# A change to a kernel

A Trainium2 kernel in raw Bass. Each change is traced through the code before it is run; then its result is given, and at the end why.

## The inputs

From the reference program:

~~~python
kernel_name = 'mk_flamingo_gated_d1_seqx_r8_348f5e'
~~~

The reference program's inputs, by name, type and shape:

~~~text
x: float32 [8, 128, 256]
ctx_2048: float32 [8, 128, 256]
g_xattn: float32 [1]
g_ffn: float32 [1]
L0_xattn_ssm_kernel: float32 [16, 256]
L0_xattn_D: float32 [16]
L0_ffn_router_w: float32 [256, 8]
L0_ffn_router_b: float32 [8]
L0_ffn_expert_w: float32 [8, 256, 256]
L0_ffn_expert_b: float32 [8, 256]
L0_ffn_out_w: float32 [256, 256]
L0_ffn_out_b: float32 [256]
~~~

## The kernel

This version passes the check below. Parts that the changes do not touch are left out, as marked.

~~~python
from contextlib import ExitStack
import concourse.bass as bass
from concourse import mybir
F32 = mybir.dt.float32
F32R = mybir.dt.float32r
U32 = mybir.dt.uint32
ALU = mybir.AluOpType
ACT = mybir.ActivationFunctionType
P = 128
HD = 8
HB = HD // 2
EPS = 1e-5
RING = 4
SLOTS = 6
RAW = 4
LOADS = 4
TOEP = ((0, 1), (1, 3), (4, 4), (8, 4), (12, 4))
BY_VECTOR = (0, 13, 18, 23, 28)
FOLDED = (2, 4)
WARM_UP = (12, 1, 6, 1, 5, 5)
SUMS = (16, 18, 19, 21)
ZTS = (27, 29, 30, 31)
ROUTER_SPLIT = 27
X_SCALES, X1_SCALES = 13, 27
ROUTER_REL = 15
WREL = (17, 21, 27)
RAW_SPLITS = (0, 1, 3, 5, 7)
LATE_SUMS = (1, 2, 3, 4)
LATE_ZTS = (10, 10, 12, 12)
LATE_ROUTE = 13
PROJECTION_SPLIT = 6
MIXED = (13, 15, 19, 21, 23, 25, 29)
PROJECTED = 5
def flamingo_kernel(nc, x, ctx_in, g_xattn, g_ffn, ssm_kernel, ssm_d, router_w, router_b, expert_w, expert_b,
                    out_w, out_b, out):
    B, S, L = x.shape
    H = ssm_kernel.shape[0]
    E = expert_w.shape[0]
    C = L // P
    G = 2
    BG = B // G
    CB = C * BG
    ND = HB * HD
    NP = ND + HB
    HX = HD + HB - 1
    BL = B // LOADS
    EP = E // 2
    assert S == P and H * HD == P and L == C * P and C == 2 and E * 4 * L * 4 <= 16 * 2048
    with ExitStack() as stack:
        def sb(name, shape, dt=F32):
            return stack.enter_context(nc.sbuf_tensor(name, shape, dt))
        def sem(name):
            return stack.enter_context(nc.semaphore(name))
        x_t = sb("x_t", [P, B * L])
        ctx_t = sb("ctx_t", [P, B * L])
        q_t = sb("q_t", [P, B * L])
        ctxT_t = sb("ctxT_t", [P, G * H * HX * CB])
        qT_t = sb("qT_t", [P, G * H * HX * CB])
        kv_t = sb("kv_t", [P, SLOTS * CB * NP])
        toep_t = sb("toep_t", [P, H * L])
        zq_t = sb("zq_t", [P, G * CB * HD * P])
        w_hi_t = sb("w_hi_t", [P, C * E * L], F32R)
# ... lines 63 to 72 left out
        obias = sb("obias", [P, L])
        rw_t = sb("rw_t", [P, C * E])
        rwlast = sb("rwlast", [P, E])
        rw_hi = sb("rw_hi", [P, C * E], F32R)
# ... lines 77 to 100 left out
        scratch = nc.dram_tensor("kpad_dram", [H, L + P], F32, kind="Internal").ap()
        xv = x_t[:, :].rearrange("p (b l) -> p b l", b=B)
        cv = ctx_t[:, :].rearrange("p (b l) -> p b l", b=B)
        qv = q_t[:, :].rearrange("p (b l) -> p b l", b=B)
# ... lines 105 to 113 left out
        zT_lo = zT_lo_t[:, :].rearrange("p (b c n) -> p b c n", b=B, c=C)
        raw = ctx_t[:, :].rearrange("p (r c n) -> p r c n", r=RAW, c=C)
        wlast = wlast_t[:, :].rearrange("p (e n) -> p e n", e=E)
        mix = mix_t[:, :].rearrange("p (s n) -> p s n", s=BG)
        taps, kpad = mix_t[0:H, 0:L], mix_t[0:H, L:2 * L + P]
# ... lines 119 to 124 left out
        lgT_sb = qT_t[0:E, 0:BG * P]
        rw = rw_t[:, :].rearrange("p (c n) -> p c n", c=C)
        topiv = topi[:, :].rearrange("p (b e) -> p b e", b=BG)
        tops = top[:, :].rearrange("p (b e) -> p b e", b=BG)
# ... lines 129 to 131 left out
        ring = [stack.enter_context(nc.psum_tensor(f"ring{i}", [P, 512], F32)) for i in range(RING)]
        red = [stack.enter_context(nc.psum_tensor(f"red{i}", [P, 512], F32)) for i in range(2)]
        zbank = stack.enter_context(nc.psum_tensor("zbank", [P, 512], F32))
        obank = stack.enter_context(nc.psum_tensor("obank", [P, 512], F32))
# ... lines 136 to 145 left out
        x_in = [sem(f"x_in{i}") for i in range(LOADS)]
        x_rows_in = [sem(f"x_rows_in{b}") for b in range(B)]
        toeplitz_in = [sem(f"toeplitz_in{i}") for i in range(len(TOEP))]
        router_in = sem("router_in")
        router_bias_in = sem("router_bias_in")
        last_rows_in = sem("last_rows_in")
        weights_in = [sem(f"weights_in{i}") for i in range(E)]
        bias_in = [sem(f"bias_in{i}") for i in range(E)]
# ... lines 154 to 169 left out
        bias_added = sem("bias_added")
        context_transposed = sem("context_transposed")
        queries_transposed = sem("queries_transposed")
        convolved = sem("convolved")
# ... lines 174 to 197 left out
        dve_products_ready = sem("dve_products_ready")
        dve_folded = sem("dve_folded")
        row_stats_ready = sem("row_stats_ready")
        moments_ready = sem("moments_ready")
# ... lines 202 to 210 left out
        tops_copied = sem("tops_copied")
        gap_ready = sem("gap_ready")
        indices_ready = sem("indices_ready")
        gate_pair_ready = sem("gate_pair_ready")
        hits_ready = sem("hits_ready")
        gates_ready = sem("gates_ready")
        mixed_in = sem("mixed_in")
        out_weights_low_ready = sem("out_weights_low_ready")
        mixture_low_ready = sem("mixture_low_ready")
        y_ready = sem("y_ready")
        block = stack.enter_context(nc.Block())
        BLOCKS = [(b, k) for k in range(EP) for b in range(BG)] + [(b, k) for b in range(BG, B) for k in range(EP)]
        def due(schedule, n):
            return [i for i, at in enumerate(schedule) if at == n]
        def added(b, k):
            return 2 * BLOCKS.index((b, k)) + 2
        def rows(src, b0, n):
            return src[b0:b0 + n].rearrange("b s l -> s b l")
        def load(eng, dst, src, done, i):
            eng.dma_start(dst[:, BL * i:BL * (i + 1), :], rows(src, BL * i, BL)).then_inc(done[i], 16)
        def by_channel(src, b):
            return bass.AP(src.tensor, b * S * L, [[L, HD], [HD * L, H], [1, L]])
        def everywhere(src, offset, n):
            return bass.AP(src.tensor, offset, [[0, P], [1, n]])
        def backwards(tensor, width, offset):
            return bass.AP(tensor, offset + P - 1, [[width, P], [P, C], [-1, P]])
        def windows(tensor, g, h):
            return bass.AP(tensor, (g * H + h) * HX * CB, [[G * H * HX * CB, P], [CB, HB], [1, HD * CB]])
        def raw_weights(sp, e):
            if e >= RAW:
                sp.wait_ge(weights_high_ready, e - RAW + 1)
                sp.wait_ge(weights_low_ready, e - RAW + 1)
            sp.dma_start(raw[:, e % RAW], expert_w[e].rearrange("(c p) n -> p c n", c=C)).then_inc(weights_in[e], 16)
        def raw_bias(sp, e):
            sp.wait_ge(weights_in[e], 16)
            sp.dma_start(raw[P - 1:P, e % RAW, 1, :], expert_b[e:e + 1, :]).then_inc(bias_in[e], 16)
        @block.sync
        def _(sp):
            sp.dma_start(taps[:, :], ssm_kernel).then_inc(taps_in, 16)
            sp.dma_start(dcol[:, :], ssm_d.rearrange("(h a) -> h a", a=1)).then_inc(taps_in, 16)
            sp.wait_ge(taps_reversed, 1)
            sp.wait_ge(constants_ready, 1)
            sp.dma_start(scratch, kpad[:, :]).then_inc(scratch_written, 16)
            for i in range(2, LOADS):
                load(sp, cv, ctx_in, context_in, i)
            sp.wait_ge(scratch_written, 16)
            for i, (h, n) in enumerate(TOEP):
                src = bass.AP(scratch.tensor, h * (P + L), [[1, P], [P + L, n], [1, L]])
                sp.dma_start(toep[:, h:h + n, :], src).then_inc(toeplitz_in[i], 16)
            for i in range(2, LOADS):
                load(sp, xn, x, x_in, i)
            for b in range(B):
                sp.dma_start(xv[:, b, :], by_channel(x, b)).then_inc(x_rows_in[b], 16)
            sp.dma_start(wlast, bass.AP(expert_w.tensor, (L - 1) * L,
                                        [[0, P], [L * L, E], [1, L]])).then_inc(last_rows_in, 16)
            sp.dma_start(rw, router_w.rearrange("(c p) n -> p c n", c=C)).then_inc(router_in, 16)
            sp.dma_start(rwlast[:, :], everywhere(router_w, (L - 1) * E, E)).then_inc(router_in, 16)
            sp.dma_start(obias[:, :], everywhere(out_b, 0, L)).then_inc(out_bias_in, 16)
            sp.dma_start(ow, out_w.rearrange("(c p) n -> p c n", c=C)).then_inc(out_weights_in, 16)
            sp.wait_ge(router_in, 32)
            sp.dma_start(rw_t[P - 1:P, E:2 * E], router_b.rearrange("(a n) -> a n", a=1)).then_inc(router_bias_in, 16)
            sp.wait_ge(context_transposed, B // BL)
            for e in range(RAW):
                raw_weights(sp, e)
            for e in range(RAW):
                raw_bias(sp, e)
            raw_weights(sp, RAW)
            for e in range(RAW + 1, E):
                raw_weights(sp, e)
                raw_bias(sp, e - 1)
            raw_bias(sp, E - 1)
            for b in range(B):
                sp.wait_ge(y_ready, b + 1)
                sp.dma_start(by_channel(out, b), xv[:, b, :]).then_inc(results_out, 16)
            sp.wait_ge(results_out, 16 * B)
        def by_vector(n):
            return n in BY_VECTOR
        def products(eng, n, done):
            g, h = divmod(n, H)
            if n % H < 2:
                eng.wait_ge(context_evacuated, 4 * (g + 1))
            if n >= SLOTS:
                eng.wait_ge(convolved, n - SLOTS + 1)
            head = ctxT[:, g, h].rearrange("p i a -> p (i a)")
            dst = kv[:, n % SLOTS].rearrange("p n a -> p (n a)")
            eng.tensor_tensor(dst[:, 0:ND * CB].rearrange("p (d i) -> p d i", d=HB),
                              head[:, 0:HD * CB].unsqueeze(1).to_broadcast([P, HB, HD * CB]), windows(ctxT_t, g, h),
                              ALU.mult)
            eng.tensor_tensor(dst[:, ND * CB:NP * CB], head[:, 0:HB * CB], head[:, HB * CB:HD * CB],
                              ALU.mult).then_inc(done, 1)
        def fold(eng, g, i, done):
            eng.wait_ge(read_out, (g + 1) * H)
            terms = zq[:, g].rearrange("p i n a -> p i (n a)")
            eng.tensor_tensor(terms[:, i], terms[:, i], terms[:, HB + i], ALU.add).then_inc(done, 1)
        @block.gpsimd
        def _(pool):
            def inverse_std(n):
                pool.tensor_tensor(rstd[:, BG * n:BG * (n + 1)], vareps[:, BG * n:BG * (n + 1)], neghalf[:, :],
                                   ALU.pow).then_inc(inverse_std_ready, 1)
            def scales(n):
                own = slice(BG * n, BG * (n + 1))
                pool.wait_ge(squares_ready, BG * n)
                pool.tensor_scalar(vareps[:, own], sumsq[:, own], 1.0 / L, EPS, ALU.mult,
                                   ALU.add).then_inc(variances_ready, 1)
                pool.wait_ge(variances_ready, n)
                inverse_std(n)
                pool.wait_ge(inverse_std_ready, n + 1)
                scale = rstd[:, own]
                if n == 1:
                    pool.wait_ge(tanh_ready, 1)
                    scale = qscale[:, own]
                    pool.tensor_scalar(scale, rstd[:, own], tgains[:, 0:1], None,
                                       ALU.mult).then_inc(late_query_scales_ready, 1)
                    pool.wait_ge(late_query_scales_ready, 1)
                pool.tensor_tensor(shift[:, own], negmean[:, own], scale, ALU.mult).then_inc(shifts_ready, 1)
            def relative(e):
                if e == 0:
                    pool.wait_ge(last_rows_in, 16)
                pool.wait_ge(bias_in[e], 16)
                r = e % RAW
                pool.tensor_tensor(raw[:, r, 0, :], raw[:, r, 0, :], wlast[:, e, :], ALU.subtract)
                pool.tensor_tensor(raw[0:P - 1, r, 1, :], raw[0:P - 1, r, 1, :], wlast[0:P - 1, e, :],
                                   ALU.subtract).then_inc(weights_relative, 1)
            def weights_low(e):
                pool.wait_ge(weights_high_ready, e + 1)
                pool.tensor_tensor(w_lo[:, :, e, :], raw[:, e % RAW], w_hi[:, :, e, :].bitcast(F32),
                                   ALU.subtract).then_inc(weights_low_ready, 1)
            pool.memset(kpad[:, L:L + P], 0.0).then_inc(constants_ready, 1)
            pool.memset(ident[:, :], 0.0).then_inc(zeroed, 1)
            pool.wait_ge(zeroed, 1)
            pool.affine_select(out=ident[:, :], in_=ident[:, :], compare_op=ALU.not_equal, fill=1.0, base=0,
                               pattern=[[-1, P]], channel_multiplier=1).then_inc(identity_ready, 1)
            pool.memset(neghalf[:, :], -0.5).then_inc(zeroed, 1)
            pool.iota(eids[:, :], pattern=[[1, E]], base=0, channel_multiplier=0,
                      allow_small_or_imprecise_dtypes=True).then_inc(constants_ready, 1)
            pool.wait_ge(zeroed, 2)
            for n in range(2 * H):
                if not by_vector(n):
                    products(pool, n, pool_products_ready)
                if n == 1:
                    pool.wait_ge(first_variances_ready, 1)
                    inverse_std(0)
                if n == X_SCALES:
                    scales(1)
                if n == ROUTER_REL:
                    pool.wait_ge(router_bias_in, 16)
                    pool.tensor_tensor(rw[:, 0], rw[:, 0], rwlast[:, :], ALU.subtract)
                    pool.tensor_tensor(rw[0:P - 1, 1], rw[0:P - 1, 1], rwlast[0:P - 1, :],
                                       ALU.subtract).then_inc(router_relative, 1)
                for i in due(WREL, n):
                    relative(i)
                for i in due(WREL, n - 2):
                    weights_low(i)
                if n == ZTS[0] - 1:
                    pool.wait_ge(queries_transposed, LOADS)
                    pool.memset(qv[:, :, L - 1:L], 1.0).then_inc(ones_ready, 1)
                if n == X1_SCALES:
                    scales(2)
            first = len(WREL)
            relative(first)
            relative(first + 1)
            fold(pool, 1, 2, pool_folded)
            weights_low(first)
            fold(pool, 1, 3, pool_folded)
            weights_low(first + 1)
            relative(first + 2)
            weights_low(first + 2)
            scales(3)
            for e in range(first + 3, E):
                relative(e)
                weights_low(e)
            for b in range(B):
                if b == 0:
                    pool.wait_ge(bias_scaled, 1)
                pool.wait_ge(z_ready, b + 1)
                pool.tensor_tensor(xv[:, b, :], xv[:, b, :], obias[:, :], ALU.add).then_inc(bias_added, 1)
        @block.scalar
        def _(act):
            act.preload_act_table(ACT.Gelu_apprx_tanh)
            for i in range(2):
                load(act, cv, ctx_in, context_in, i)
            for i in range(2):
                load(act, xn, x, x_in, i)
            act.dma_start(gains[:, 0:1], everywhere(g_xattn, 0, 1)).then_inc(gains_in, 16)
            act.dma_start(gains[:, 1:2], everywhere(g_ffn, 0, 1)).then_inc(gains_in, 16)
            def evacuate(dst, banks, ready, g, c, done):
                act.wait_ge(ready, (g + 1) * BG // BL)
                src = banks[c][:, :].rearrange("p (h i b) -> p h i b", h=H, i=HD)
                own = dst[:, g, :, :, BG * c:BG * (c + 1)]
                act.activation(own[:, :, 0:HD], src, ACT.Copy).then_inc(done, 1)
                act.activation(own[:, :, HD:HX], src[:, :, 0:HX - HD], ACT.Copy).then_inc(done, 1)
            def statistics(n):
                b, calls = n % B, n - BG
                if n >= B:
                    act.wait_ge(x1_ready, b + 1)
                elif b % BL == 0:
                    act.wait_ge(x_in[b // BL], 16)
                rows = xv if n >= B else xn
                act.activation(junk[:, 0:L], rows[:, b, :], ACT.Identity, scale=-1.0 / L,
                               accum_out=negmean[:, n:n + 1]).then_inc(means_ready, 1)
                act.wait_ge(means_ready, calls + 1)
                if calls:
                    act.wait_ge(squares_ready, calls)
                act.activation(junk[:, L:2 * L], rows[:, b, :], ACT.Square, bias=negmean[:, n:n + 1],
                               accum_out=sumsq[:, n:n + 1]).then_inc(squares_ready, 1)
            def queries(i):
                act.wait_ge(shifts_ready, 1)
                for b in range(BL * i, BL * (i + 1)):
                    act.activation(backwards(q_t, B * L, b * L), xn[:, b, :].rearrange("p (c n) -> p c n", c=C),
                                   ACT.Identity, scale=qscale[:, b:b + 1],
                                   bias=shift[:, b:b + 1]).then_inc(late_queries_ready, 1)
            def split_weights(e):
                act.wait_ge(weights_relative, e + 1)
                act.activation(w_hi[:, :, e, :], raw[:, e % RAW], ACT.Copy).then_inc(weights_high_ready, 1)
            def projection_high():
                act.wait_ge(out_weights_in, 16)
                act.activation(ow_hi_t[:, :], ow_t[:, :], ACT.Copy).then_inc(out_weights_high_ready, 1)
            def normalise(b):
                if b % BG == 0:
                    act.wait_ge(shifts_ready, 2 + b // BG)
                    act.wait_ge(ones_ready, 1)
                act.activation(qv[:, b, 0:L - 1], xv[:, b, 0:L - 1], ACT.Identity, scale=rstd[:, B + b:B + b + 1],
                               bias=shift[:, B + b:B + b + 1]).then_inc(z_ready, 1)
            def z_high(b):
                act.wait_ge(zT_ready, b + 1)
                act.activation(zT_hi[:, b].rearrange("p c n -> p (c n)"), zbanks[b % 2][:, 0:L],
                               ACT.Copy).then_inc(z_high_ready, 1)
            def route(g):
                act.wait_ge(logits_ready, g + 1)
                act.activation(lgT_sb[:, :], red[0][0:E, :], ACT.Copy).then_inc(logits_evacuated, 1)
            def half_gains():
                act.wait_ge(tanh_ready, 1)
                act.activation(halfg[:, 0:1], tgains[:, 1:2], ACT.Copy, scale=0.5).then_inc(half_gains_ready, 1)
                act.activation(halfg[:, 1:2], tgains[:, 1:2], ACT.Copy, scale=-0.5).then_inc(half_gains_ready, 1)
            def scale_bias():
                act.wait_ge(out_bias_in, 16)
                act.activation(obias[:, :], obias[:, :], ACT.Identity, scale=tgains[:, 1:2]).then_inc(bias_scaled, 1)
            def route_gates(g):
                act.wait_ge(gap_ready, g + 1)
                act.activation(tgap[:, :], gap[:, :], ACT.Tanh, scale=0.5).then_inc(gap_tanh_ready, 1)
                act.wait_ge(gap_tanh_ready, g + 1)
                act.wait_ge(half_gains_ready, 2)
                if g:
                    act.wait_ge(gates_ready, g)
                for k in range(2):
                    act.activation(gate2[:, BG * k:BG * (k + 1)], tgap[:, :], ACT.Identity, scale=halfg[:, k:k + 1],
                                   bias=halfg[:, 0:1]).then_inc(gate_pair_ready, 1)
            def activate(n):
                for e, m in ((0, 1), (1, 1)) if n == len(BLOCKS) - 1 else ((0, 2),):
                    act.wait_ge(experts_ready, n + e + 1)
                    y = ring[(n + e) % RING][:, 0:L * m]
                    act.activation(y, y, ACT.Gelu_apprx_tanh).then_inc(gelu_ready, 1)
            def mixed(b):
                act.wait_ge(mixture_transposed, b + 1)
                if b >= 2:
                    act.wait_ge(projected, b - 1)
                act.activation(mixT_hi[:, b % 2], obank[:, 0:C * P], ACT.Copy).then_inc(mixture_high_ready, 1)
            for c in range(C):
                evacuate(ctxT, red, context_transposed, 0, c, context_evacuated)
            act.wait_ge(gains_in, 32)
            act.activation(tgains[:, :], gains[:, :], ACT.Tanh).then_inc(tanh_ready, 1)
            half_gains()
            for c in range(C):
                evacuate(ctxT, red, context_transposed, 1, c, context_evacuated)
            evacuate(qT, (zbank, obank), queries_transposed, 0, 0, act_queries_evacuated)
            for b in range(BG, B):
                statistics(b)
            for i in range(2, LOADS):
                queries(i)
            for c in range(C):
                evacuate(qT, (zbank, obank), queries_transposed, 1, c, act_queries_evacuated)
            split_weights(0)
            split_weights(1)
            statistics(B)
            statistics(B + 1)
            split_weights(2)
            statistics(B + 2)
            statistics(B + 3)
            normalise(0)
            normalise(1)
            for b in range(BG):
                z_high(b)
                if b + 2 < BG:
                    normalise(b + 2)
            route(0)
            scale_bias()
            projection_high()
            for j, (b, k) in enumerate(BLOCKS):
                activate(j)
                for i in due(LATE_SUMS[1:], j):
                    statistics(B + BG + i + 1)
                for i in due(RAW_SPLITS, j):
                    split_weights(len(WREL) + i)
                if j == 1:
                    route_gates(0)
                    statistics(B + BG)
                if j == LATE_ZTS[0] - 2:
                    normalise(BG)
                    normalise(BG + 1)
                if j == LATE_ZTS[0] - 1:
                    normalise(BG + 2)
                    normalise(BG + 3)
                for i in due(LATE_ZTS, j):
                    z_high(BG + i)
                if j == LATE_ROUTE:
                    route(1)
                if j == LATE_ROUTE + 2:
                    route_gates(1)
                for i in due(MIXED, j):
                    mixed(i)
            act.wait_ge(mixture_transposed, B)
            act.activation(last_mixT[:, 0:P], obank[:, 0:P], ACT.Copy).then_inc(mixture_high_ready, 1)
        @block.tensor
        def _(pe):
            pe.wait_ge(identity_ready, 1)
            def warm_up(n, bank):
                for _ in range(n):
                    pe.transpose(bank[:, 0:P], ident[:, :], ident[:, :])
            def transposed(src, banks, produced, i):
                for c in range(C):
                    for b in range(BL * i, BL * (i + 1)):
                        last = pe.transpose(banks[c][:, :].rearrange("p (n b) -> p n b", b=BG)[:, :, b % BG],
                                            src[:, b, P * c:P * (c + 1)], ident[:, :])
                last.then_inc(produced, 1)
            def context(i):
                pe.wait_ge(context_in[i], 16)
                if i >= 2:
                    pe.wait_ge(context_evacuated, 4)
                transposed(cv, red, context_transposed, i)
            def queries(i):
                if i < 2:
                    pe.wait_ge(first_queries_ready, BL * (i + 1))
                else:
                    pe.wait_ge(late_queries_ready, BL * (i - 1))
                if i >= 2:
                    pe.wait_ge(act_queries_evacuated, 2)
                    pe.wait_ge(dve_queries_evacuated, 2)
                transposed(qv, (zbank, obank), queries_transposed, i)
            def ring_free(n):
                last = n - RING
                if last >= 2 * H:
                    pe.wait_ge(mixed_in, 2 * (last - 2 * H + 1))
                elif last >= 0:
                    pe.wait_ge(read_out, last + 1)
            def convolve(n):
                g, h = divmod(n, H)
                for i, (first, _) in enumerate(TOEP):
                    if n == first:
                        pe.wait_ge(toeplitz_in[i], 16)
                if by_vector(n):
                    pe.wait_ge(dve_products_ready, BY_VECTOR.index(n) + 1)
                else:
                    pe.wait_ge(pool_products_ready, n + 1 - sum(by_vector(m) for m in range(n)))
                ring_free(n)
                y = ring[n % RING][:, 0:NP * CB].rearrange("p (n a) -> p n a", a=CB)
                src = kv[:, n % SLOTS]
                first, second = slice(0, BG), slice(BG, CB)
                within, past = toep[:, h, P:2 * P], toep[:, h, 0:P]
                pe.matmul(y[:, :, first], within, src[:, :, first], start=True, stop=True)
                pe.matmul(y[:, :, second], past, src[:, :, first], start=True, stop=False)
                pe.matmul(y[:, :, second], within, src[:, :, second], start=False, stop=True).then_inc(convolved, 1)
            def sum_channels(b):
                g = b // BG
                if b % BG == 0:
                    pe.wait_ge(read_out, (g + 1) * H)
                if b >= 2:
                    pe.wait_ge(x1_ready, b - 1)
                if b == BG:
                    pe.wait_ge(logits_evacuated, 1)
                if b == BG + 1:
                    pe.wait_ge(indices_ready, 1)
                pe.wait_ge(dve_folded, (2, 4)[g])
                if g:
                    pe.wait_ge(pool_folded, 2)
                slots = [i for i in range(HD) if not HB <= i < HB + FOLDED[g]]
                for c in range(C):
                    for i in slots:
                        last = pe.matmul(red[b % 2][:, P * c:P * (c + 1)], zq[:, g, i, :, BG * c + b % BG], ident[:, :],
                                         is_transpose=True, start=(i == 0), stop=(i == slots[-1]))
                last.then_inc(summed, 1)
            def z_transposed(b):
                pe.wait_ge(z_ready, b + 1)
                if b >= 2:
                    pe.wait_ge(z_low_ready, b - 1)
                if b == BG:
                    pe.wait_ge(gates_ready, 1)
                for c in range(C):
                    last = pe.transpose(zbanks[b % 2][:, P * c:P * (c + 1)], qv[:, b, P * c:P * (c + 1)], ident[:, :])
                last.then_inc(zT_ready, 1)
            def route_logits(g):
                pe.wait_ge(router_split_ready, 2)
                pe.wait_ge(z_low_ready, BG * (g + 1))
                pe.wait_ge(x1_ready, BG * (g + 1))
                own = slice(BG * g, BG * (g + 1))
                for c in range(C):
                    for n, (w, z) in enumerate(((rw_hi, zT_hi), (rw_hi, zT_lo), (rw_lo, zT_hi))):
                        last = pe.matmul(red[0][0:E, :], w[:, E * c:E * (c + 1)], z[:, own, c, :],
                                         start=(c == 0 and n == 0), stop=(c == C - 1 and n == 2))
                last.then_inc(logits_ready, 1)
            def route_rows(g):
                pe.wait_ge(logits_evacuated, g + 1)
                for b in range(BG):
                    last = pe.transpose(red[1][:, E * b:E * (b + 1)], lgT_sb[:, P * b:P * (b + 1)], ident[0:E, 0:E])
                last.then_inc(logit_rows_ready, 1)
            def experts(n, b, k):
                ring_free(2 * H + n)
                h = ring[n % RING]
                if b == 0:
                    pe.wait_ge(weights_low_ready, 2 * k + 2)
                for e, m in ((0, 1), (1, 1)) if n == len(BLOCKS) - 1 else ((0, 2),):
                    if e:
                        h = ring[(n + 1) % RING]
# ... lines 623 to 632 left out
            def mix_transposed(b):
                pe.wait_ge(mixed_in, added(b, EP - 1))
                if b:
                    pe.wait_ge(mixture_low_ready, b)
                else:
                    pe.wait_ge(act_queries_evacuated, LOADS - 1)
                for c in range(C):
                    last = pe.transpose(obank[:, P * c:P * (c + 1)], mix[:, b % BG, P * c:P * (c + 1)], ident[:, :])
                last.then_inc(mixture_transposed, 1)
            def last_mixture():
                pe.wait_ge(mixture_low_ready, B - 1)
                for c in range(C):
                    pe.wait_ge(mixed_in, 2 * len(BLOCKS) + c)
                    pe.transpose((obank, red[1])[c][:, 0:P], mix[:, (B - 1) % BG, P * c:P * (c + 1)],
                                 ident[:, :]).then_inc(mixture_transposed, 1)
                pe.wait_ge(y_ready, B - 1)
                pe.wait_ge(mixture_high_ready, B)
                pe.matmul(zbank[:, 0:L], last_mixT[:, 0:P], ow[:, 0, :], start=True, stop=False)
                pe.wait_ge(mixture_low_ready, B)
                pe.matmul(zbank[:, 0:L], last_mixT[:, P:2 * P], ow[:, 1, :], start=False,
                          stop=True).then_inc(projected, 1)
# ... lines 654 to 670 left out
            for n in range(2 * H):
# ... lines 672 to 677 left out
                if n == 15:
                    queries(3)
                for i in due(SUMS, n):
                    sum_channels(i)
                for i in due(ZTS, n):
                    z_transposed(i)
            route_logits(0)
            for j, (b, k) in enumerate(BLOCKS):
                experts(j, b, k)
                for i in due(LATE_SUMS, j):
                    sum_channels(BG + i)
                for i in due(LATE_ZTS, j):
                    z_transposed(BG + i)
                if j == 0:
# ... lines 692 to 694 left out
                if j == LATE_ROUTE + 1:
                    route_rows(1)
                for i in due(MIXED, j - PROJECTED):
                    project(i)
                for i in due(MIXED, j):
                    mix_transposed(i)
            project(B - 2)
# ... lines 702 to 704 left out
        def _(dve):
            def statistics(b):
                dve.bn_stats(stats[:, 6 * b:6 * (b + 1)], xn[:, b, :]).then_inc(row_stats_ready, 1)
                dve.wait_ge(row_stats_ready, b + 1)
                dve.bn_aggr(mvv[:, b, :], stats[:, 6 * b:6 * (b + 1)]).then_inc(moments_ready, 1)
            def query_scales():
                dve.wait_ge(inverse_std_ready, 1)
                dve.wait_ge(tanh_ready, 1)
                dve.tensor_scalar(qscale[:, 0:BG], rstd[:, 0:BG], tgains[:, 0:1], None,
                                  ALU.mult).then_inc(first_query_scales_ready, 1)
            def evacuate_queries():
                dve.wait_ge(queries_transposed, 2)
                src = obank[:, :].rearrange("p (h i b) -> p h i b", h=H, i=HD)
                own = qT[:, 0, :, :, BG:CB]
                dve.tensor_copy(own[:, :, 0:HD], src).then_inc(dve_queries_evacuated, 1)
                dve.tensor_copy(own[:, :, HD:HX], src[:, :, 0:HX - HD]).then_inc(dve_queries_evacuated, 1)
            def queries(i):
                dve.wait_ge(first_query_scales_ready, 1)
                for b in range(BL * i, BL * (i + 1)):
                    dve.tensor_scalar(backwards(q_t, B * L, b * L), xn[:, b, :].rearrange("p (c n) -> p c n", c=C),
                                      mvv[:, b, 0:1], qscale[:, b:b + 1], ALU.subtract,
                                      ALU.mult).then_inc(first_queries_ready, 1)
            def query_products(n):
                g, h = divmod(n, H)
                if h == 0:
                    dve.wait_ge(act_queries_evacuated, 4 * g + 2)
                    dve.wait_ge(dve_queries_evacuated, 2)
                dve.wait_ge(convolved, n + 1)
                y = ring[n % RING][:, 0:NP * CB]
                pairs = y[:, 0:ND * CB].rearrange("p (d i a) -> p d i a", d=HB, i=HD)
                far = y[:, ND * CB:NP * CB].rearrange("p (i a) -> p i a", i=HB)
                q = qT[:, g, h]
                def terms(first, outer, inner, count):
                    at = (g * HD * P + h + first) * CB
                    return bass.AP(zq_t, at, [[G * CB * HD * P, P], *outer, [inner * CB, count], [1, CB]])
                dve.tensor_tensor(terms(HB * P, [[P * CB, HB]], H, HD), pairs,
                                  windows(qT_t, g, h).rearrange("p d (i a) -> p d i a", i=HD), ALU.mult)
                dve.tensor_tensor(terms(H, [[(P + H) * CB, HB - 1]], H, HD), pairs[:, 1:HB],
                                  q[:, 0:HD].unsqueeze(1).to_broadcast([P, HB - 1, HD, CB]), ALU.mult)
                dve.tensor_tensor(terms(0, [], P + H, HB), far, q[:, HB:HD], ALU.mult)
                dve.tensor_tensor(terms((HB - 1) * P + HB * H, [], H, HB), far, q[:, 0:HB],
                                  ALU.mult).then_inc(read_out, 1)
            def residual(b):
                dve.wait_ge(summed, b + 1)
                dve.wait_ge(x_rows_in[b], 16)
                row = xv[:, b, :].rearrange("p (c n) -> p c n", c=C)
                dve.tensor_tensor(row, backwards(red[b % 2], 512, 0), row, ALU.add).then_inc(x1_ready, 1)
            def z_low(b):
                dve.wait_ge(z_high_ready, b + 1)
                dve.tensor_tensor(zT_lo[:, b].rearrange("p c n -> p (c n)"), zbanks[b % 2][:, 0:L],
                                  zT_hi[:, b].rearrange("p c n -> p (c n)").bitcast(F32),
                                  ALU.subtract).then_inc(z_low_ready, 1)
            def projection_low():
                dve.wait_ge(out_weights_high_ready, 1)
                dve.tensor_tensor(ow_lo_t[:, :], ow_t[:, :], ow_hi_t[:, :].bitcast(F32),
                                  ALU.subtract).then_inc(out_weights_low_ready, 1)
            def mix_low(b):
                dve.wait_ge(mixture_high_ready, b + 1)
                dve.tensor_tensor(mixT_lo[:, b % 2], obank[:, 0:C * P], mixT_hi[:, b % 2].bitcast(F32),
                                  ALU.subtract).then_inc(mixture_low_ready, 1)
            def router_split():
                dve.wait_ge(router_relative, 1)
                dve.tensor_copy(rw_hi[:, :], rw_t[:, :]).then_inc(router_split_ready, 1)
                dve.wait_ge(router_split_ready, 1)
                dve.tensor_tensor(rw_lo[:, :], rw_t[:, :], rw_hi[:, :].bitcast(F32),
                                  ALU.subtract).then_inc(router_split_ready, 1)
            def choose(g):
                dve.wait_ge(logit_rows_ready, g + 1)
                for b in range(BG):
                    dve.max(topv[:, b, :], lgv[:, b, :]).then_inc(tops_ready, 1)
                dve.wait_ge(tops_ready, BG * (g + 1))
                dve.tensor_copy(tops, topv).then_inc(tops_copied, 1)
                dve.wait_ge(tops_copied, g + 1)
                if g:
                    dve.wait_ge(gap_tanh_ready, g)
                dve.tensor_tensor(gap[:, :], topv[:, :, 0], tops[:, :, 1], ALU.subtract).then_inc(gap_ready, 1)
                for b in range(BG):
                    last = dve.max_index(topiv[:, b, :], tops[:, b, :], lgv[:, b, :])
                last.then_inc(indices_ready, 1)
                dve.wait_ge(indices_ready, 3 * g + 1)
                dve.tensor_copy(topfv.rearrange("p k b -> p b k"), topiv[:, :, 0:2]).then_inc(indices_ready, 1)
                dve.wait_ge(indices_ready, 3 * g + 2)
                dve.tensor_tensor(hitv, eids[:, :].unsqueeze(1).unsqueeze(1).to_broadcast([P, 2, BG, E]),
                                  topfv.unsqueeze(3).to_broadcast([P, 2, BG, E]),
                                  ALU.is_equal).then_inc(indices_ready, 1)
            def weigh(g):
                dve.wait_ge(gate_pair_ready, 2 * g + 2)
                dve.wait_ge(indices_ready, 3 * g + 3)
                for k, weighed in enumerate((hitv[:, 0], lesser)):
                    dve.tensor_tensor(weighed, hitv[:, k],
                                      gate2[:, BG * k:BG * (k + 1)].unsqueeze(2).to_broadcast([P, BG, E]),
                                      ALU.mult).then_inc(hits_ready, 1)
                dve.wait_ge(hits_ready, 2 * g + 2)
                dve.tensor_tensor(gates[:, BG * g:BG * (g + 1), :], hitv[:, 0], lesser,
                                  ALU.add).then_inc(gates_ready, 1)
            def accumulate(n, b, k):
                dve.wait_ge(gelu_ready, n + 1)
                if k == 0 and b % BG == 0:
                    dve.wait_ge(gates_ready, b // BG + 1)
                if k == 0 and b >= BG:
                    dve.wait_ge(mixture_transposed, b - BG + 1)
                acc = mix[:, b % BG, :]
                for e in range(2):
                    gate = gates[:, b, 2 * k + e:2 * k + e + 1]
                    if n == len(BLOCKS) - 1 and e == 1:
                        dve.wait_ge(gelu_ready, n + 2)
                        dve.wait_ge(mixed_in, 2 * n + 1)
                        for c in range(C):
                            half = acc[:, P * c:P * (c + 1)]
                            dve.scalar_tensor_tensor(out=half, in0=ring[(n + 1) % RING][:, P * c:P * (c + 1)],
                                                     scalar=gate, in1=half, op0=ALU.mult, op1=ALU.add).then_inc(mixed_in, 1)
                    elif k == 0 and e == 0:
                        dve.tensor_scalar(acc, ring[n % RING][:, 0:L], gate, None, ALU.mult).then_inc(mixed_in, 1)
                    else:
                        dve.wait_ge(mixed_in, 2 * n + 1 if e else added(b, k - 1))
                        dve.scalar_tensor_tensor(out=acc, in0=ring[n % RING][:, L * e:L * (e + 1)], scalar=gate,
                                                 in1=acc, op0=ALU.mult, op1=ALU.add).then_inc(mixed_in, 1)
            def finish(b):
                dve.wait_ge(projected, b + 1)
                dve.wait_ge(bias_added, b + 1)
                dve.tensor_tensor(xv[:, b, :], zbank[:, 0:L], xv[:, b, :], ALU.add).then_inc(y_ready, 1)
            dve.wait_ge(taps_in, 32)
            dve.tensor_copy(kpad[:, 0:L - 1], bass.AP(mix_t, L - 1, [[BG * L, H], [-1, L - 1]]))
            dve.tensor_tensor(kpad[:, L - 1:L], taps[:, 0:1], dcol[:, :], ALU.add).then_inc(taps_reversed, 1)
            for b in range(BG):
                if b % BL == 0:
                    dve.wait_ge(x_in[b // BL], 16)
                statistics(b)
            dve.wait_ge(moments_ready, BG)
            dve.tensor_scalar(vareps[:, 0:BG], mvv[:, :, 1], EPS, None, ALU.add).then_inc(first_variances_ready, 1)
            products(dve, 0, dve_products_ready)
            query_scales()
            queries(0)
            queries(1)
            evacuate_queries()
            for n in range(2 * H):
                if by_vector(n + 3):
                    products(dve, n + 3, dve_products_ready)
                query_products(n)
                if n == H - 1:
                    for i in range(FOLDED[0]):
                        fold(dve, 0, i, dve_folded)
                if n == ROUTER_SPLIT:
                    router_split()
                for i in due(SUMS, n - 1):
                    residual(i)
                for i in due(ZTS, n):
                    z_low(i)
            for i in range(2):
                fold(dve, 1, i, dve_folded)
            choose(0)
            weigh(0)
            for j, (b, k) in enumerate(BLOCKS):
                if j == LATE_SUMS[0]:
                    residual(BG)
                if j == PROJECTION_SPLIT:
                    projection_low()
                for i in due(LATE_SUMS[1:], j):
                    residual(BG + i + 1)
                for i in due(LATE_ZTS, j):
                    z_low(BG + i)
                accumulate(j, b, k)
                if j == LATE_ROUTE + 1:
                    choose(1)
                if j == LATE_ROUTE + 2:
                    weigh(1)
                for i in due(MIXED, j - PROJECTED):
                    finish(i)
                for i in due(MIXED, j):
                    mix_low(i)
            finish(B - 2)
            dve.wait_ge(mixture_transposed, B + 1)
            dve.tensor_copy(last_mixT[:, P:2 * P], red[1][:, 0:P]).then_inc(mixture_low_ready, 1)
            finish(B - 1)
_INS = ["x", "ctx_2048", "g_xattn", "g_ffn", "L0_xattn_ssm_kernel", "L0_xattn_D", "L0_ffn_router_w", "L0_ffn_router_b",
        "L0_ffn_expert_w", "L0_ffn_expert_b", "L0_ffn_out_w", "L0_ffn_out_b"]
def kernel(**inputs):
    import numpy as _np
    import concourse.bacc as _bacc
    from concourse import mybir as _mybir
    from concourse.bass_utils import run_bass_kernel_spmd as _run
    nc = _bacc.Bacc("TRN2", target_bir_lowering=False, num_devices=1)
    arrays, args = {}, []
    for name in _INS:
        a = _np.ascontiguousarray(inputs[name])
        arrays[f"in_{name}"] = a
        args.append(nc.dram_tensor(f"in_{name}", a.shape, _mybir.dt.from_np(a.dtype), kind="ExternalInput").ap())
    shape = inputs["x"].shape
    args.append(nc.dram_tensor("out_0", shape, _mybir.dt.float32, kind="ExternalOutput").ap())
    flamingo_kernel(nc, *args)
    r = _run(nc, [arrays], core_ids=[0])
    return r.results[0]["out_0"]
~~~

## The check

Each version is built for the chip and then run in the instruction-level simulator with its race detector on. The run must end, and the outputs must be finite and agree with the reference within bounds. A version can fail by a data race, a semaphore race, a deadlock, NaN or inf, wrong values, a read of memory that it has not written, or a refusal by the build. The simulator fills memory that was never written with NaN and refuses most reads of bytes that still belong to an earlier tile. The race detector takes semaphore waits and drains, with what follows from them, as order. Queue order serves between TensorE's matmuls and transposes, except in the row-tile case below; on another engine it does not order a compute instruction's write after an earlier compute instruction's read, whatever the distance. It also counts as data races, when nothing orders them, two engines on one PSUM bank and 32-partition quadrant, reads included; two matmuls from different row tiles of one tiling mode into one bank and quadrant; and two Pool instructions in which different Q7 cores both read or both write the same 16 partitions, the cores being counted from each operand's start partition. A wait on an engine's compute instruction covers its earlier compute instructions. Most reads of SBUF or PSUM bytes last written under another tensor's name are refused, padding included.

## Change 1, to the kernel above

~~~diff
--- before.py
+++ after.py
@@ -15,18 +15,19 @@
 RAW = 4
 LOADS = 4
 TOEP = ((0, 1), (1, 3), (4, 4), (8, 4), (12, 4))
-BY_VECTOR = (0, 13, 18, 23, 28)
-FOLDED = (2, 4)
+BY_VECTOR = (0, 9, 14, 19, 24)
+FOLDED = (0, 4)
 WARM_UP = (12, 1, 6, 1, 5, 5)
-SUMS = (16, 18, 19, 21)
-ZTS = (27, 29, 30, 31)
-ROUTER_SPLIT = 27
-X_SCALES, X1_SCALES = 13, 27
+SUMS = (18, 20, 22, 24)
+ZTS = (31, 31, 31, 31)
+ROUTER_SPLIT = 21
+X_SCALES, X1_SCALES = 12, 31
 ROUTER_REL = 15
-WREL = (17, 21, 27)
+WREL = (13, 17, 21)
+EARLY = 3
 RAW_SPLITS = (0, 1, 3, 5, 7)
-LATE_SUMS = (1, 2, 3, 4)
-LATE_ZTS = (10, 10, 12, 12)
+LATE_SUMS = (3, 4, 5, 6)
+LATE_ZTS = (11, 11, 12, 12)
 LATE_ROUTE = 13
 PROJECTION_SPLIT = 6
 MIXED = (13, 15, 19, 21, 23, 25, 29)
@@ -241,6 +242,9 @@
                 sp.wait_ge(weights_high_ready, e - RAW + 1)
                 sp.wait_ge(weights_low_ready, e - RAW + 1)
             sp.dma_start(raw[:, e % RAW], expert_w[e].rearrange("(c p) n -> p c n", c=C)).then_inc(weights_in[e], 16)
+        def last_rows(sp, e, n):
+            src = bass.AP(expert_w.tensor, e * L * L + (L - 1) * L, [[0, P], [L * L, n], [1, L]])
+            sp.dma_start(wlast[:, e:e + n, :], src).then_inc(last_rows_in, 16)
         def raw_bias(sp, e):
             sp.wait_ge(weights_in[e], 16)
             sp.dma_start(raw[P - 1:P, e % RAW, 1, :], expert_b[e:e + 1, :]).then_inc(bias_in[e], 16)
@@ -259,23 +263,25 @@
                 sp.dma_start(toep[:, h:h + n, :], src).then_inc(toeplitz_in[i], 16)
             for i in range(2, LOADS):
                 load(sp, xn, x, x_in, i)
-            for b in range(B):
-                sp.dma_start(xv[:, b, :], by_channel(x, b)).then_inc(x_rows_in[b], 16)
-            sp.dma_start(wlast, bass.AP(expert_w.tensor, (L - 1) * L,
-                                        [[0, P], [L * L, E], [1, L]])).then_inc(last_rows_in, 16)
+            last_rows(sp, 0, EARLY)
             sp.dma_start(rw, router_w.rearrange("(c p) n -> p c n", c=C)).then_inc(router_in, 16)
             sp.dma_start(rwlast[:, :], everywhere(router_w, (L - 1) * E, E)).then_inc(router_in, 16)
+            sp.wait_ge(context_transposed, B // BL)
+            for e in range(EARLY):
+                raw_weights(sp, e)
+            sp.wait_ge(router_in, 32)
+            sp.dma_start(rw_t[P - 1:P, E:2 * E], router_b.rearrange("(a n) -> a n", a=1)).then_inc(router_bias_in, 16)
+            for e in range(EARLY):
+                raw_bias(sp, e)
+            for b in range(BG):
+                sp.dma_start(xv[:, b, :], by_channel(x, b)).then_inc(x_rows_in[b], 16)
+            last_rows(sp, EARLY, E - EARLY)
             sp.dma_start(obias[:, :], everywhere(out_b, 0, L)).then_inc(out_bias_in, 16)
             sp.dma_start(ow, out_w.rearrange("(c p) n -> p c n", c=C)).then_inc(out_weights_in, 16)
-            sp.wait_ge(router_in, 32)
-            sp.dma_start(rw_t[P - 1:P, E:2 * E], router_b.rearrange("(a n) -> a n", a=1)).then_inc(router_bias_in, 16)
-            sp.wait_ge(context_transposed, B // BL)
-            for e in range(RAW):
-                raw_weights(sp, e)
-            for e in range(RAW):
-                raw_bias(sp, e)
-            raw_weights(sp, RAW)
-            for e in range(RAW + 1, E):
+            raw_weights(sp, EARLY)
+            for b in range(BG, B):
+                sp.dma_start(xv[:, b, :], by_channel(x, b)).then_inc(x_rows_in[b], 16)
+            for e in range(EARLY + 1, E):
                 raw_weights(sp, e)
                 raw_bias(sp, e - 1)
             raw_bias(sp, E - 1)
@@ -324,8 +330,7 @@
                     pool.wait_ge(late_query_scales_ready, 1)
                 pool.tensor_tensor(shift[:, own], negmean[:, own], scale, ALU.mult).then_inc(shifts_ready, 1)
             def relative(e):
-                if e == 0:
-                    pool.wait_ge(last_rows_in, 16)
+                pool.wait_ge(last_rows_in, 16 if e < EARLY else 32)
                 pool.wait_ge(bias_in[e], 16)
                 r = e % RAW
                 pool.tensor_tensor(raw[:, r, 0, :], raw[:, r, 0, :], wlast[:, e, :], ALU.subtract)
@@ -477,9 +482,9 @@
                 statistics(b)
             for i in range(2, LOADS):
                 queries(i)
+            split_weights(0)
             for c in range(C):
                 evacuate(qT, (zbank, obank), queries_transposed, 1, c, act_queries_evacuated)
-            split_weights(0)
             split_weights(1)
             statistics(B)
             statistics(B + 1)
@@ -579,8 +584,8 @@
                     pe.wait_ge(logits_evacuated, 1)
                 if b == BG + 1:
                     pe.wait_ge(indices_ready, 1)
-                pe.wait_ge(dve_folded, (2, 4)[g])
                 if g:
+                    pe.wait_ge(dve_folded, 2)
                     pe.wait_ge(pool_folded, 2)
                 slots = [i for i in range(HD) if not HB <= i < HB + FOLDED[g]]
                 for c in range(C):
@@ -841,19 +846,16 @@
                 if by_vector(n + 3):
                     products(dve, n + 3, dve_products_ready)
                 query_products(n)
-                if n == H - 1:
-                    for i in range(FOLDED[0]):
-                        fold(dve, 0, i, dve_folded)
                 if n == ROUTER_SPLIT:
                     router_split()
                 for i in due(SUMS, n - 1):
                     residual(i)
                 for i in due(ZTS, n):
                     z_low(i)
-            for i in range(2):
-                fold(dve, 1, i, dve_folded)
+            fold(dve, 1, 0, dve_folded)
             choose(0)
             weigh(0)
+            fold(dve, 1, 1, dve_folded)
             for j, (b, k) in enumerate(BLOCKS):
                 if j == LATE_SUMS[0]:
                     residual(BG)
~~~

### Trace

1. The diff, hunk by hunk.
 - Constants: new `BY_VECTOR`, `FOLDED = (0, 4)`, `SUMS`, `ZTS`, `ROUTER_SPLIT`, `X_SCALES`/`X1_SCALES`, `WREL`, `EARLY = 3`, `LATE_SUMS = (3, 4, 5, 6)` and `LATE_ZTS`. These move work on `kv`, `red`, `zbanks`, `raw` and `rw`.
 - New helper `last_rows`: DMA of `wlast[:, e:e + n, :]`, increments `last_rows_in`.
 - SP queue: expert weights 0 to 2 come earlier, `x_rows_in` loads are split into two halves, and `wlast` comes in two DMAs.
 - `relative`: waits `last_rows_in` for 16 or 32.
 - ACT: `split_weights(0)` moves ahead of the second query evacuation.
 - PE: the `dve_folded` wait is now 2, and only for g = 1.
 - DVE: folds of group 0 removed, `fold(dve, 1, 1, ...)` moved after `weigh(0)`.

2. Vector products. `if by_vector(n + 3)` issues products 9, 14, 19, 24 at n = 6, 11, 16, 21. Product 9 waits `convolved` for 9 - 6 + 1 = 4, and convolutions up to 6 precede. Product 19 has n % H = 3 and takes no context wait; product 14 waits for 9 and 24 for 19, all below the iteration reached. `convolve` counts with `BY_VECTOR.index(n) + 1`, so the values 1 to 5 match. Nothing stalls here.

3. Folding. For g = 0, `not HB <= i < HB + FOLDED[g]` excludes the empty range 4 to 4, so all eight slots of `zq` are summed. The wait `read_out` for 16 remains, so every term is written. For g = 1, slots 0 to 3 are summed, with folds 0, 1 by DVE and 2, 3 by Pool. `dve_folded` now reaches only 2, which is exactly the new wait. The counts agree.

4. Group 0 sums. PE issues them at n = 18, 20, 22, 24; `due(SUMS, n - 1)` gives residuals at n = 19, 21, 23, 25. `sum_channels(2)` waits `x1_ready` for 1, produced at 19, and sum 3 waits for 2, produced at 21. The bank `red[b % 2]` is thereby free. All four z transposes now come at n = 31. `z_transposed(2)` waits `z_low_ready` 1, and DVE runs `z_low(0)` at n = 31 after `query_products(31)`, whose convolution PE issued first. The chain closes.

5. ACT order. `split_weights(0)` waits `weights_relative` 1, from Pool after product 13. Does Pool need anything later on ACT? `scales(1)` at n = 12 waits `squares_ready` 4, already given by `statistics(4..7)`. Product 13 waits `convolved` 8, which needs only group 0. Then `relative(0)` waits `bias_in[0]`; SP reaches that after `context_transposed` 4 and `router_in` 32. No cycle appears. `weights_low(0)` at n = 15 waits `weights_high_ready` 1, given by this split.

6. The `raw` slots alias `ctx_t`. SP still waits `context_transposed` 4 before the first raw DMA, and `raw_weights(4)` keeps its waits for split and low of expert 0. Expert 3 uses slot 3, and its bias follows `raw_weights(sp, 4)`; Pool does `relative(3)` after its loop, when experts 0 to 2 are done. Those lines close the aliasing question.

7. `last_rows_in`: is 16 a proof that rows 0 to 2 landed? `last_rows(sp, 0, EARLY)` and `last_rows(sp, EARLY, E - EARLY)` share the semaphore. Between them SP waits on `context_transposed`, `router_in` and `weights_in`, never on `last_rows_in`, and Pool's wait does not gate SP. The Trainium skill's DMA page says completion is not FIFO per issuing engine, and that two DMAs in flight on one semaphore can fill the count with the later one's early engine completions. So it is open whether `pool.wait_ge(last_rows_in, 16 ...)` can be met by a mixture. That is a possible semaphore race. The first DMA is three rows on 128 partitions, and several transfers stand between.

8. `LATE_SUMS` moved from (1, 2, 3, 4) to (3, 4, 5, 6). Which consumers follow the constant, and which do not? PE: `sum_channels(4)` after `experts(3)`. DVE: `if j == LATE_SUMS[0]: residual(BG)`, so at j = 3, before `accumulate(3)`. ACT: `due(LATE_SUMS[1:], j)` puts `statistics(13..15)` at j = 4, 5, 6. But the first one is literal: `if j == 1: route_gates(0); statistics(B + BG)`, and the diff does not touch it.

9. Run that part by hand, B = 8, BG = 4.
 - ACT j = 0: `activate(0)`, `gelu_ready` 1. j = 1: `activate(1)`, `gelu_ready` 2; a split; `route_gates(0)`; then `statistics(12)`. There b = 4 and `act.wait_ge(x1_ready, b + 1)` asks for 5.
 - `x1_ready` is incremented only in `residual`. Group 0 gives 4. The fifth is `residual(4)`, on DVE at j = 3.
 - DVE: `weigh(0)` gets its gates, `fold(1, 1)` runs, `accumulate(0)` passes at `gelu_ready` 1, `accumulate(1)` at 2. `accumulate(2)` asks `dve.wait_ge(gelu_ready, n + 1)`, that is 3.
 - `gelu_ready` 3 comes from `activate(2)`, at ACT j = 2, behind the `x1_ready` wait.

10. Does another path release it? Only `activate` increments `gelu_ready`, one per block here, and `due(...)` supplies no earlier residual. PE can even finish `sum_channels(4)`: `experts(3)` needs `read_out` 32, `dve_folded` reaches 2. But `residual(4)` sits behind `accumulate(2)` in DVE's program order, and the Trainium skill gives ACT and DVE strict FIFO queues. In the earlier version `residual(BG)` came at j = 1, ahead of `accumulate(1)`, so this cycle did not exist. Part of `experts` and the lines at PE j == 0 are left out, but they lie on neither edge of the cycle.

11. Remaining places. `ROUTER_SPLIT = 21` waits `router_relative`, from Pool at n = 15, without a cycle. The `xv` loads for b = 4 to 7 come before any of their residuals, each with its own semaphore.

12. Weighing. ACT waits for `x1_ready` 5 before `activate(2)`, while DVE waits for `gelu_ready` 3 before `residual(4)`; this holds on every schedule. The shared `last_rows_in` is a lesser, earlier but only possible fault, and it is the rival forecast. The expected outcome is that the run never ends, stuck in the expert loop.

Verdict before the run: it deadlocks (chance of passing: 3 in 100).

### Result

The version deadlocked.

~~~text
DeadlockException: Deadlock detected!
simulate(): machine quiescent with 13 timeline(s) still parked — deadlock:
  Core 0: DVE waits for ACT, ACT waits for DVE.
  Core 0: DVE is stuck at I-1586 (TensorScalarPtr, kernel.py:822): gelu_ready (Sem184) is 2 and must be >= 3. ACT I-444 (Activation, kernel.py:467) would add 1, but comes 3 instructions after I-439, where ACT is stuck; 30 more instructions would add to it.
  Core 0: ACT is stuck at I-439 (Activation, kernel.py:414): x1_ready (Sem196) is 4 and must be >= 5. DVE I-1591 (TensorTensor, kernel.py:756) would add 1, but comes 3 instructions after I-1586, where DVE is stuck; 3 more instructions would add to it.
  Core 0: PE is stuck at I-971 (EventSemaphore, just 
~~~

## Trying a fix

Steps 8 to 10 found it: ACT, at `x1_ready` 4 of 5, blocks DVE, at `gelu_ready` 2 of 3; PE's line is cut. `statistics(B + BG)` must follow `LATE_SUMS[0]`. `RAW_SPLITS` must likewise trail `statistics(15)`, and step 7's shared `last_rows_in` gets an SP wait.

~~~diff
--- before.py
+++ after.py
@@ -26,5 +26,5 @@
 WREL = (13, 17, 21)
 EARLY = 3
-RAW_SPLITS = (0, 1, 3, 5, 7)
+RAW_SPLITS = (0, 1, 3, 6, 7)
 LATE_SUMS = (3, 4, 5, 6)
 LATE_ZTS = (11, 11, 12, 12)
@@ -276,4 +276,5 @@
             for b in range(BG):
                 sp.dma_start(xv[:, b, :], by_channel(x, b)).then_inc(x_rows_in[b], 16)
+            sp.wait_ge(last_rows_in, 16)
             last_rows(sp, EARLY, E - EARLY)
             sp.dma_start(obias[:, :], everywhere(out_b, 0, L)).then_inc(out_bias_in, 16)
@@ -509,4 +510,5 @@
                 if j == 1:
                     route_gates(0)
+                if j == LATE_SUMS[0]:
                     statistics(B + BG)
                 if j == LATE_ZTS[0] - 2:
~~~

At j = 3 `activate(2)` has run, so `residual(4)` can supply `x1_ready` 5. Split 6 at j = 5 would wait for `relative(6)`, behind `scales(3)` and its twelfth square at j = 6; at 6 it follows `statistics(15)`. SP's wait orders the second row load after the first count. No new cycle shows in the printed code. Buffer aliases in left-out lines remain the chief risk. Chance of passing: 84 in 100.

The patched version passed the check.

The pass confirms that the three hunks together end the run; it tests none alone, and the patched version was not run on a chip. They remove both cycles, and `split_weights(6)` comes one trip later; they also give up a little: SP must now wait before the second row load. Not all of `RAW_SPLITS` "must likewise trail": only its 5 was at fault, and `relative(6)` ahead of `scales(3)` would serve too. Two semaphores could replace the SP wait.

## Why change 1 failed

Two waits deadlock when each engine's wait stands before the increment the other needs. That comes from the code's waits and strict FIFO; a chip would hang as well (not run). Before the change `LATE_SUMS[0]` was 1, like the literal, and `statistics(15)` at j = 4 preceded split 6. For a wait for at least 16, an uncounted increment must follow the wait or the counted ones. Before the change a single row DMA made every increment of `last_rows_in`, so none was uncounted.

The trace in hindsight. Steps 8 to 10 decided the result, and what they found holds.

No step follows split 6: with `statistics(15)` moved to j = 6, ACT at j = 5 would wait for `relative(6)`, behind `scales(3)`, which waits `squares_ready` 12. The first deadlock hid this one, and the patched version removes both, so no message shows it.

On step 7's doubt about `last_rows_in`: in the failing version the second DMA's increments do not follow Pool's wait, but SP issues them after its waits on `router_in` and `weights_in`, whose DMAs it issued after the first row DMA. In the patched version SP's wait on `last_rows_in` orders the second DMA's increments after the first count. A mixed count on a chip was not tried.

To carry over. When a schedule constant moves a producer in one engine's loop, search the other engines' loops for literal trip numbers and sibling schedules tied to the old value. Then compare each wait's trip with the last increment that the other engine can reach.
